# A change to a kernel

A Trainium2 kernel in raw Bass. Each change is traced through the code before it is run; then its result is given, and at the end why.

## The inputs

From the reference program:

~~~python
kernel_name = 'mk_flamingo_gated_d1_seqx_r4_4e4fe0'
~~~

The reference program's inputs, by name, type and shape:

~~~text
x: float32 [2, 1024, 256]
ctx_768: float32 [2, 64, 192]
g_xattn: float32 [1]
g_ffn: float32 [1]
L0_xattn_g_x: float32 [256]
L0_xattn_b_x: float32 [256]
L0_xattn_g_c: float32 [192]
L0_xattn_b_c: float32 [192]
L0_xattn_Wq: float32 [256, 1024]
L0_xattn_Wk: float32 [192, 1024]
L0_xattn_Wv: float32 [192, 1024]
L0_xattn_Wo: float32 [1024, 256]
L0_ffn_router_w: float32 [256, 8]
L0_ffn_router_b: float32 [8]
L0_ffn_w1: float32 [8, 256, 512]
L0_ffn_b1: float32 [8, 512]
L0_ffn_w2: float32 [8, 512, 256]
L0_ffn_b2: float32 [8, 256]
L0_ffn_sw1: float32 [2, 256, 512]
L0_ffn_sb1: float32 [2, 512]
L0_ffn_sw2: float32 [2, 512, 256]
L0_ffn_sb2: float32 [2, 256]
~~~

## The kernel

This version passes the check below. Parts that the changes do not touch are left out, as marked.

~~~python
import numpy as np
import concourse.bass as bass
from concourse import mybir
from contextlib import ExitStack
F32 = mybir.dt.float32
F32R = mybir.dt.float32r
I32 = mybir.dt.int32
U32 = mybir.dt.uint32
ALU = mybir.AluOpType
ACT = mybir.ActivationFunctionType
AX = mybir.AxisListType
P = 128
BATCH, SEQ, D = 2, 1024, 256
TOK = BATCH * SEQ
NT = TOK // P
TPB = SEQ // P
KD = D // P
H, DH, CTX, CDIM = 16, 64, 64, 192
NPAIR = H // 2
HJ = H * CTX
KC, CK = 2, CDIM // 2
E, S, HID = 8, 2, 512
HC = HID // P
SHC = S * HC
TOPK = 2
SLOT_TILES = TOK * TOPK // P + E - 1
SLOTS = SLOT_TILES * P
SUB = 256
TPS = SUB // P
NSUB = TOK // SUB
EARLY = 6
PAIRS = SHC // 2
BANK = 512
INNER = H * DH
EPS = 1e-5
SCALE = 1.0 / np.sqrt(DH)
# ... lines 37 to 44 stand in the diff
          router_w, router_b, w1, b1, w2, b2, sw1, sb1, sw2, sb2, out):
    st = ExitStack()
    with st:
        def sb(name, shape, dt=F32):
            return st.enter_context(nc.sbuf_tensor(name, shape, dt))
        def sem(name):
# ... lines 51 to 63 stand in the diff
        AT_W2 = AT_STEP + 2 * SUB * 2 + 2 * HT_WORDS
        END = AT_W2 + W_WORDS
# ... lines 66 to 70 left out
        def at_words(name, shape, word, dt=F32):
            return nc.alloc_sbuf_tensor_at(name, shape, dt, offset=origin + 4 * word)
# ... lines 73 to 79 stand in the diff
        VW = split("VW", [P, BATCH, NPAIR, D], AT_W + 2 * A_WORDS, AT_W + 3 * A_WORDS)
        w1_raw = at_words("w1_raw", [P, E, KD, HID], AT_W)
        w1_s = split("w1", [P, E, KD, HID], AT_W + W_WORDS, AT_W)
        w2_raw = at_words("w2_raw", [P, E, HC, D], AT_W2)
        w2_s = split("w2", [P, E, HC, D], AT_W2_HI, AT_W2)
# ... lines 85 to 92 left out
        def row_of(word, specs):
            got = []
# ... lines 95 to 99 left out
        (ctx_sb, cn, cnT, kbd, wqT), end = row_of(AT_W + 2 * A_WORDS, [
            ("ctx_sb", [P, CDIM], F32), ("cn", [P, CDIM], F32), ("cnT", [P, KC, P], F32),
            ("kbd", [P, NPAIR, BATCH, P], F32), ("wqT", [P, NPAIR, KD, P], F32)])
        assert end <= AT_W + 4 * A_WORDS
        (Eb0, Eb1, half_sum, zbuf, xn_raw, xn_hi, xn_lo, pt_hi, pt_lo, ybuf, yTb, vbd), scratch = row_of(AT_STEP, [
# ... lines 105 to 107 left out
            ("ybuf", [P, 2, D], F32), ("yTb", [P, 2, KD, P], F32), ("vbd", [P, NPAIR, BATCH, P], F32)])
# ... lines 109 to 118 stand in the diff
             ("iota_e_i", [P, E], I32), ("iota_tile_i", [P, NT], I32), ("iota_slot_i", [P, SLOT_TILES], I32),
             ("iota_e", [P, E], F32), ("iota_tile", [P, NT], F32), ("iota_slot", [P, SLOT_TILES], F32),
# ... lines 121 to 134 left out
        def shared_buffers(name, cols_at, stage_at):
            return (split(name + "_cols", [P, TPS, KD, P], cols_at, cols_at + KD * SUB),
                    at_words(name + "_stage", [P, 2, 2, SUB], stage_at),
# ... lines 138 to 150 stand in the diff
        gx_col, bx_col = (vec_col[:, SHC + i * KD:SHC + (i + 1) * KD] for i in range(2))
        gc_col, bc_col = (cvec_col[:, i * KC:(i + 1) * KC] for i in range(2))
# ... lines 153 to 158 left out
        tg = sb("tg", [P, 2])
        half_tg = sb("half_tg", [P, 1])
        minus_half = sb("minus_half", [P, NT])
        eps_col, warm = sb("eps_col", [P, 1]), sb("warm", [P, 1])
        stc, mvc, vec, rc = sb("stc", [P, 6]), sb("mvc", [P, 2]), sb("vec", [P, 1]), sb("rc", [P, 1])
# ... lines 164 to 172 stand in the diff
        ld_ctx, ld_cvec, ld_k, ld_v, ld_o, ld_small, ld_gate, ld_b2 = (
            sem(n) for n in ("ld_ctx", "ld_cvec", "ld_k", "ld_v", "ld_o", "ld_small", "ld_gate", "ld_b2"))
        NX, NQ = 4, 2
# ... lines 176 to 183 stand in the diff
        kv_zeroed, cvec_psum, cvec_ready, vec_psum, vec_ready, kv_psum, kv_ready, wqt_psum, wqt_ready = (
            sem(n) for n in ("kv_zeroed", "cvec_psum", "cvec_ready", "vec_psum", "vec_ready", "kv_psum", "kv_ready",
                             "wqt_psum", "wqt_ready"))
        fold_psum, fold_hi, fold_lo, vw_psum, vw_hi, vw_lo = (
            sem(n) for n in ("fold_psum", "fold_hi", "fold_lo", "vw_psum", "vw_hi", "vw_lo"))
        st1_ready, mv1_ready, r1_step, r1_ready, tg_ready, htg_ready = (
            sem(n) for n in ("st1_ready", "mv1_ready", "r1_step", "r1_ready", "tg_ready", "htg_ready"))
        z_ready, zt_psum, xn_raw_ready, xn_hi_ready, xn_ready, s_psum, max_ready, sub_ready, exp_ready = (
            sem(n) for n in ("z_ready", "zt_psum", "xn_raw_ready", "xn_hi_ready", "xn_ready", "s_psum", "max_ready",
                             "sub_ready", "exp_ready"))
        half_ready, sum_ready, rcp_ready, p_ready, pt_psum, pt_hi_ready, pt_lo_ready, o_psum = (
            sem(n) for n in ("half_ready", "sum_ready", "rcp_ready", "p_ready", "pt_psum", "pt_hi_ready", "pt_lo_ready",
                             "o_psum"))
        x1_ready, st2_ready, mv2_ready, ve2_ready, r2_ready, y_ready, y_kept = (
            sem(n) for n in ("x1_ready", "st2_ready", "mv2_ready", "ve2_ready", "r2_ready", "y_ready", "y_kept"))
        yt_psum, yt_ready, l_psum, l_ready, val_ready, idx_ready, top_kept = (
            sem(n) for n in ("yt_psum", "yt_ready", "l_psum", "l_ready", "val_ready", "idx_ready", "top_kept"))
        sw_hi_ready, sw_ready, w1_hi_ready, w1_ready, w2_hi_ready, w2_dve, w2_pool = (
            sem(n) for n in ("sw_hi_ready", "sw_ready", "w1_hi_ready", "w1_ready", "w2_hi_ready", "w2_dve", "w2_pool"))
        route, chosen_ready, count_psum, dif_ready, ex_ready, pos_ready, routed_all = (
            sem(n) for n in ("route", "chosen_ready", "count_psum", "dif_ready", "ex_ready", "pos_ready", "routed_all"))
        cols_hi, cols_ready, comb_ready, ct_psum, bias_hi, cur_ready, sh_psum, sh_raw, sh_hi, sh_lo, acc_psum, acc_free = (
# ... lines 206 to 223 stand in the diff
        def peeled(t):
# ... lines 225 to 235 left out
        def attention(eng, step, before={}):
# ... lines 237 to 243 left out
            for i in range(LOOP1, STEPS.stop):
                if i in before:
                    before[i]()
                step(i, i % 2, lambda t: 0 <= t < NT, i)
# ... lines 248 to 259 stand in the diff
        def turn_of(c):
            return c - len(LATER)
# ... lines 262 to 266 left out
        def experts(eng):
# ... lines 268 to 271 left out
        def routed(eng, step, before={}):
            for s in range(ROUTED0):
                if s in before:
                    before[s]()
                step(s, s % 2, s)
            with eng.Fori(0, (ROUTED1 - ROUTED0) // UNROLL) as j:
                for u in range(UNROLL):
                    step(j * UNROLL + (u + ROUTED0), (u + ROUTED0) % 2, u + ROUTED0)
# ... lines 280 to 287 stand in the diff
        def _(sp):
# ... lines 289 to 292 left out
            sp.dma_start(wk_sb[0:CK], Wk.rearrange("(k p) n -> p k n", p=CK)).then_inc(ld_k, 16)
            n = NT // NX
            sp.dma_start(xs_all[:, 0:n, :], x_rows[:, 0:n, :]).then_inc(ld_x[0], 16)
            sp.dma_start(wv_sb[0:CK], Wv.rearrange("(k p) n -> p k n", p=CK)).then_inc(ld_v, 16)
            for i in range(1, NX):
                sp.dma_start(xs_all[:, i * n:(i + 1) * n, :], x_rows[:, i * n:(i + 1) * n, :]).then_inc(ld_x[i], 16)
# ... lines 299 to 307 left out
            sp.wait_ge(rows_zeroed, 1)
            for n in range(COPIES):
# ... lines 310 to 351 stand in the diff
            nc.gpsimd.memset(eps_col[:, :], EPS).then_inc(consts_a, 1)
            nc.gpsimd.memset(ones[:, :], 1.0).then_inc(consts_a, 1)
            pool.wait_ge(consts_a, 3)
            nc.gpsimd.affine_select(out=ident[:, :], in_=ones[:, :], compare_op=ALU.is_equal, fill=0.0, base=0,
                                    pattern=[[-1, P]], channel_multiplier=1).then_inc(consts, 1)
            nc.gpsimd.affine_select(out=before[:, :], in_=ones[:, :], compare_op=ALU.is_gt, fill=0.0, base=0,
                                    pattern=[[1, P]], channel_multiplier=-1).then_inc(consts, 1)
            nc.gpsimd.memset(kbd[:, :, :, :], 0.0).then_inc(kv_zeroed, 1)
            pool.wait_ge(cmv_ready, 1)
            nc.gpsimd.tensor_scalar(vec[:, :], mvc[:, 1:2], EPS, None, ALU.add).then_inc(cve_ready, 1)
            pool.wait_ge(cve_ready, 1)
            nc.gpsimd.tensor_tensor(rc[:, :], vec[:, :], minus_half[:, 0:1], ALU.pow).then_inc(crc_ready, 1)
            nc.gpsimd.memset(vbd[:, :, :, :], 0.0).then_inc(kv_zeroed, 1)
# ... lines 365 to 379 stand in the diff
                nc.gpsimd.tensor_tensor(ra[:, g], ve1[:, g], minus_half[:, g], ALU.pow).then_inc(r1_step, 1)
                pool.wait_ge(r1_step, n + 2)
                nc.gpsimd.tensor_tensor(rq[:, g], ra[:, g], ra[:, g], ALU.mult).then_inc(r1_step, 1)
                pool.wait_ge(r1_step, n + 3)
                nc.gpsimd.tensor_tensor(rq[:, g], rq[:, g], mv1[:, g, 1], ALU.mult).then_inc(r1_step, 1)
                pool.wait_ge(r1_step, n + 4)
                nc.gpsimd.tensor_scalar(rq[:, g], rq[:, g], EPS, None, ALU.add).then_inc(r1_step, 1)
                pool.wait_ge(r1_step, n + 5)
                nc.gpsimd.tensor_tensor(rb[:, g], rq[:, g], minus_half[:, g], ALU.pow).then_inc(r1_step, 1)
# ... lines 389 to 397 stand in the diff
                q = 1 - par
# ... lines 399 to 429 left out
            def columns_rest(c):
                pool.wait_ge(cols_hi, c + 1)
                nc.gpsimd.tensor_tensor(cols_l[:, :, :, :], yT[:, c * TPS:(c + 1) * TPS, :, :],
                                        cols_h[:, :, :, :].bitcast(F32), ALU.subtract).then_inc(cols_ready, 1)
            attention(pool, step, {-1: lambda: twice(1), NT - 2: beside_last})
            for c in LATER:
                for j in range(PAIRS):
                    pool.wait_ge(sh_hi, c * PAIRS + j + 1)
                    pair = slice(2 * j, 2 * j + 2)
                    nc.gpsimd.tensor_tensor(hT_l[:, pair, :], stage[:, j % 2, :, :], hT_h[:, pair, :].bitcast(F32),
# ... lines 440 to 464 stand in the diff
                act.dma_start(cvec_rows[n * KC:(n + 1) * KC, :], v.rearrange("(k p) -> k p", p=CK)).then_inc(ld_cvec, 16)
            act.wait_ge(consts_a, 1)
            nc.scalar.activation(warm[:, :], minus_half[:, 0:1], ACT.Exp)
            at_row = 0
            for v, n in ((sb1.rearrange("s (m p) -> (s m) p", p=P), SHC), (g_x.rearrange("(k p) -> k p", p=P), KD),
                         (b_x.rearrange("(k p) -> k p", p=P), KD), (b1.rearrange("e (m p) -> (e m) p", p=P), E * HC)):
                act.dma_start(vec_rows[at_row:at_row + n, :], v).then_inc(ld_small, 16)
# ... lines 472 to 511 left out
            def step(i, par, has, fixed):
# ... lines 513 to 544 left out
                if has(i - 1):
# ... lines 546 to 548 left out
                    src = bank[7][:, 0:D].rearrange("p (k n) -> p k n", k=KD)
# ... lines 550 to 557 stand in the diff
                    nc.scalar.activation(sw_s[0][:, piece], sw_raw[:, piece], ACT.Copy).then_inc(sw_hi_ready, 1)
# ... lines 559 to 565 stand in the diff
                    if not (peeled(c) and c * PAIRS + j < 2):
                        act.wait_ge(sh_lo, c * PAIRS + (j - 1))
                    for u in range(2):
                        last = nc.scalar.activation(stage[:, j % 2, u, :], bank[2 + j][:, u * SUB:(u + 1) * SUB], ACT.Gelu,
                                                    bias=sb1_col[:, 2 * j + u:2 * j + u + 1])
# ... lines 571 to 576 stand in the diff
                act.wait_ge(yt_ready, TPS)
                columns(0, early)
# ... lines 579 to 583 left out
            columns(1, early)
# ... lines 585 to 625 stand in the diff
                else:
# ... lines 627 to 633 stand in the diff
                    act.wait_ge(ht_lo, s)
# ... lines 635 to 637 left out
                last.then_inc(ht_raw, 1)
# ... lines 639 to 650 stand in the diff
                shared(c, late)
        @block.tensor
        def _(pe):
            pe.wait_ge(consts, 2)
# ... lines 655 to 720 left out
            def step(i, par, has, fixed):
# ... lines 722 to 768 left out
                def output(parts, start, stop):
                    b = i // TPB
                    n = 0
                    for p_part, v_part in parts:
                        for c in range(NPAIR):
                            last = nc.tensor.matmul(bank[1][:, 0:D], p_part[:, c, :],
                                                    v_part[:, at(b), c, :].rearrange("p b n -> p (b n)"),
                                                    start=start and n == 0, stop=stop and n == NPAIR - 1)
                            n += 1
                    return last
# ... lines 779 to 894 left out
            def step(s, par, u):
# ... lines 896 to 921 left out
            expert, fetch = experts(pe)
# ... lines 923 to 937 left out
        def _(dve):
# ... lines 939 to 978 left out
            def values_rest(pieces):
                for n in pieces:
# ... lines 981 to 983 left out
                    nc.vector.tensor_tensor(VW[1][:, b, c:c + 2, :], bank[VW_BANKS[n]].rearrange("p (c n) -> p c n", c=2),
                                            VW[0][:, b, c:c + 2, :].bitcast(F32), ALU.subtract).then_inc(vw_lo, 1)
            def small_things():
                dve.wait_ge(ld_b2, (2 + 2 * COPIES) * 16)
                nc.vector.tensor_copy(bias_rows[:, :], b2_rows[:, :]).then_inc(b2_hi, 1)
                dve.wait_ge(b2_hi, 1)
                r = slice(2 * GAP, 3 * GAP)
# ... lines 991 to 997 stand in the diff
            def alone():
                dve.wait_ge(consts, 2)
            def step(i, par, has, fixed):
                q = 1 - par
                if has(i - 1):
                    dve.wait_ge(o_psum, i)
                    row = xs_all[:, at(i - 1), :].rearrange("p a d -> p (a d)")
                    nc.vector.scalar_tensor_tensor(row, bank[1][:, 0:D], tg[:, 0:1], row, ALU.mult, ALU.add
                                                   ).then_inc(x1_ready, 1)
# ... lines 1007 to 1031 left out
                if has(i + 1):
                    alone()
                    dve.wait_ge(half_ready, i + 2)
                    nc.vector.tensor_reduce(sm[:, q, :], half_sum[:, :, :], AX.X, ALU.add).then_inc(sum_ready, 1)
# ... lines 1036 to 1039 left out
                    dve.wait_ge(tg_ready, 1)
                if has(i - 1):
# ... lines 1042 to 1048 stand in the diff
                if has(i + 2):
                    alone()
                    dve.wait_ge(s_psum, i + 3)
                    scores = psum[:, (2 + 2 * par) * BANK:(4 + 2 * par) * BANK].rearrange("p (h j) -> p h j", h=H)
                    nc.vector.tensor_reduce(mx[:, par, :], scores, AX.X, ALU.max).then_inc(max_ready, 1)
                if has(i - 2):
# ... lines 1055 to 1057 left out
                    nc.vector.tensor_tensor(lg[:, par, :], bank[0][:, 0:E], rb_bc[:, :], ALU.add).then_inc(l_ready, 1)
# ... lines 1059 to 1073 left out
            def columns_rest(c, buffers):
                cols_h, cols_l = buffers[0]
                dve.wait_ge(cols_hi, c + 1)
                nc.vector.tensor_tensor(cols_l[:, :, :, :], yT[:, bass.ds(c * TPS, TPS), :, :],
                                        cols_h[:, :, :, :].bitcast(F32), ALU.subtract).then_inc(cols_ready, 1)
# ... lines 1079 to 1084 left out
            def bias_weights(c, with_later=False):
                for n, b in enumerate((c, c - DELAY) if with_later else (c,)):
                    last = nc.vector.tensor_copy(
                        comb_cur[:, n, :, :].rearrange("p t (n e) -> p t n e", n=COPIES)[:, :, :, 0:BIAS_ROWS],
                        comb[:, bass.ds(b * TPS, TPS), :].unsqueeze(2).broadcast_to([P, TPS, COPIES, BIAS_ROWS]))
                last.then_inc(comb_ready, 1)
# ... lines 1091 to 1119 left out
            nc.vector.tensor_tensor(chosen[:, :, :], oh[:, 0, :, :], oh[:, 1, :, :], ALU.add).then_inc(chosen_ready, 1)
# ... lines 1121 to 1125 left out
            link(nc.vector.tensor_tensor(prob[:, 1, :], ex[:, :], prob[:, 0, :], ALU.mult))
            for k in range(TOPK):
# ... lines 1128 to 1134 stand in the diff
            for t in range(TPS):
# ... lines 1136 to 1165 left out
            nc.vector.tensor_copy(pos[:, :, :], pos_f[:, :, :]).then_inc(pos_ready, 1)
# ... lines 1167 to 1173 left out
            def w2_rest(e):
# ... lines 1175 to 1218 stand in the diff
                dve.wait_ge(ht_hi, s + 1)
                nc.vector.tensor_tensor(hr_lo[:, par, :, :], hr[:, :, :], hr_hi[:, par, :, :].bitcast(F32), ALU.subtract
                                        ).then_inc(ht_lo, 1)
            def step(s, par, u):
                if not peeled(s) or s >= 2:
                    dve.wait_ge(ht_raw, s - 1)
                nc.vector.tensor_copy(b1_cur[:, par, :], b1_col[:, bass.ds(expert(u) * HC, HC)]).then_inc(b1_ready, 1)
                dve.wait_ge(h_psum, s + 1)
# ... lines 1227 to 1261 stand in the diff
def kernel(**inputs):
# ... lines 1263 to 1276 left out
~~~

## The check

Each version is built for the chip and then run in the instruction-level simulator with its race detector on. The run must end, and the outputs must be finite and agree with the reference within bounds. A version can fail by a data race, a semaphore race, a deadlock, NaN or inf, wrong values, a read of memory that it has not written, or a refusal by the build. The simulator fills memory that was never written with NaN and refuses most reads of bytes that still belong to an earlier tile.

## Change 1, to the kernel above

~~~diff
--- before.py
+++ after.py
@@ -37,8 +37,9 @@
 BIAS_ROWS = E + S
 GROUPS = ((0, 4), (4, 8), (8, NT))
 LEAD = 4
-ROW = D + 1 + E
-IN_RING = 4
+GROUP_OUT = 4
+TABLE_FIRST = 4
+NAME = 3
 COPIES = 3
 GAP = 32
 def build(nc, x, ctx, g_xattn, g_ffn, g_x, b_x, g_c, b_c, Wq, Wk, Wv, Wo,
@@ -51,13 +52,14 @@
             return st.enter_context(nc.semaphore(name))
         psum = st.enter_context(nc.psum_tensor("psum", [P, 8 * BANK], F32))
         bank = [psum[:, i * BANK:(i + 1) * BANK] for i in range(8)]
-        x_slot = nc.dram_tensor("x_slot", [SLOTS, ROW], F32, kind="Internal").ap()
-        y_acc = nc.dram_tensor("y_acc", [TOK + SLOTS, D], F32, kind="Internal").ap()
+        y_rows = nc.dram_tensor("y_rows", [TOK, D], F32, kind="Internal").ap()
+        names = nc.dram_tensor("names", [SLOTS, NAME], F32, kind="Internal").ap()
+        y_tok = nc.dram_tensor("y_tok", [TOPK * TOK + SLOTS, D], F32, kind="Internal").ap()
         HT_WORDS, W_WORDS, SW_WORDS = SHC * SUB, E * HC * D, S * KD * HID
         AT_X = 0
         AT_COLS = AT_X + NT * D
         AT_Y = AT_COLS + 2 * KD * SUB
-        AT_YT = AT_Y + NT * ROW
+        AT_YT = AT_Y + 2 * KC * INNER
         AT_W = AT_YT + KD * TOK
         AT_SW = AT_W + 2 * W_WORDS
         AT_STEP = AT_SW + 4 * SW_WORDS
@@ -73,7 +75,6 @@
         def split(name, shape, hi_word, lo_word):
             return (at_words(name + "_hi", shape, hi_word, F32R), at_words(name + "_lo", shape, lo_word, F32R))
         xs_all = at_words("xs_all", [P, NT, D], AT_X)
-        y_all = at_words("y_all", [P, NT, ROW], AT_Y)
         yT = at_words("yT", [P, NT, KD, P], AT_YT)
         A_WORDS = BATCH * KD * HJ
         A = split("A", [P, BATCH, KD, HJ], AT_W, AT_W + A_WORDS)
@@ -109,10 +110,10 @@
         Eb = (Eb0, Eb1)
         NVEC, NCVEC = SHC + 2 * KD + E * HC, 2 * KC
         PADT, PADE = NT // 2, E // 2
-        (zero_row, vec_rows, cvec_rows, b2_rows, st1, ones, before, iota_e_i, iota_tile_i, iota_slot_i,
+        (no_names, vec_rows, cvec_rows, b2_rows, st1, ones, before, iota_e_i, iota_tile_i, iota_slot_i,
          iota_e, iota_tile, iota_slot, oh, chosen, run_t0, run_t1, run_e0, run_e1, full_tile, tiles_e, start_e, tot, place, picked, pos_f, passed,
          emap_f, val, idx, prob, dif, ex, den, mv1, ve1, ra, rq, rb, r1, mx, sm, rinv, lg, v8, i8), end = row_of(scratch, [
-             ("zero_row", [P, ROW], F32), ("vec_rows", [NVEC, P], F32), ("cvec_rows", [NCVEC, CK], F32),
+             ("no_names", [P, SLOT_TILES, NAME], F32), ("vec_rows", [NVEC, P], F32), ("cvec_rows", [NCVEC, CK], F32),
              ("b2_rows", [COPIES * GAP, D], F32),
              ("st1", [P, NT, 6], F32), ("ones", [P, P], F32),
              ("before", [P, P], F32),
@@ -138,13 +139,13 @@
                     split(name + "_hT", [P, SHC, SUB], stage_at + 4 * SUB, stage_at + 4 * SUB + HT_WORDS))
         early = shared_buffers("early", AT_COLS, AT_STEP)
         late = shared_buffers("late", AT_W + W_WORDS, AT_W + W_WORDS + 2 * KD * SUB)
-        y_late = at_words("y_late", [P, NT - EARLY * TPS, D], AT_W)
-        assert (NT - EARLY * TPS) * D <= W_WORDS and 2 * KD * SUB + 4 * SUB + 2 * HT_WORDS <= W_WORDS
+        y_got = [at_words(f"y_got{i}", [P, NT, D], AT_W + i * NT * D) for i in range(2)]
+        assert 2 * NT * D <= W_WORDS and 2 * KD * SUB + 4 * SUB + 2 * HT_WORDS <= W_WORDS
         (xsl, xsT_hi, xsT_lo, hs, hr, hr_hi, hr_lo, ysl), end = row_of(AT_STEP, [
-            ("xsl", [P, 2, ROW], F32), ("xsT_hi", [P, KD, P], F32R), ("xsT_lo", [P, KD, P], F32R),
+            ("xsl", [P, 2, D], F32), ("xsT_hi", [P, KD, P], F32R), ("xsT_lo", [P, KD, P], F32R),
             ("hs", [P, HID], F32), ("hr", [P, HC, P], F32), ("hr_hi", [P, 2, HC, P], F32R),
             ("hr_lo", [P, 2, HC, P], F32R), ("ysl", [P, 2, D], F32)])
-        assert end <= AT_W2 and ROW <= 2 * SUB
+        assert end <= AT_W2
         ident = sb("ident", [P, P])
         vec_col, cvec_col = sb("vec_col", [P, NVEC]), sb("cvec_col", [CK, NCVEC])
         sb1_col = vec_col[:, 0:SHC]
@@ -164,9 +165,8 @@
         st2, mv2, ve2, r2 = sb("st2", [P, 2, 6]), sb("mv2", [P, 2, 2]), sb("ve2", [P, 2]), sb("r2", [P, 2])
         pos = sb("pos", [P, TOPK, NT], I32)
         emap = sb("emap", [P, SLOT_TILES], I32)
-        dest = sb("dest", [P, SLOT_TILES], I32)
-        spare = sb("spare", [P, SLOT_TILES], I32)
-        w_cur = sb("w_cur", [P, IN_RING])
+        named = sb("named", [P, TOPK, NT, NAME])
+        table = sb("table", [P, SLOT_TILES, NAME])
         comb = sb("comb", [P, NT, BIAS_ROWS])
         comb_cur = sb("comb_cur", [P, 2, TPS, COPIES * GAP])
         bias_w = sb("bias_w", [COPIES * GAP, 2, SUB], F32R)
@@ -176,8 +176,8 @@
         ld_q = [sem(f"ld_q{i}") for i in range(NQ)]
         ld_x = [sem(f"ld_x{i}") for i in range(NX)]
         ld_sw, ld_w1, ld_w2 = (sem(n) for n in ("ld_sw", "ld_w1", "ld_w2"))
-        consts, consts_a, counters, zeros_ready, zero_filled, rows_zeroed, b2_hi, b2_ready = (
-            sem(n) for n in ("consts", "consts_a", "counters", "zeros_ready", "zero_filled", "rows_zeroed", "b2_hi",
+        consts, consts_a, counters, zeros_ready, names_filled, rows_zeroed, b2_hi, b2_ready = (
+            sem(n) for n in ("consts", "consts_a", "counters", "zeros_ready", "names_filled", "rows_zeroed", "b2_hi",
                              "b2_ready"))
         cst_ready, cmv_ready, cve_ready, crc_ready, cn_ready, cnt_psum, cnt_ready = (
             sem(n) for n in ("cst_ready", "cmv_ready", "cve_ready", "crc_ready", "cn_ready", "cnt_psum", "cnt_ready"))
@@ -206,18 +206,20 @@
             sem(n) for n in ("cols_hi", "cols_ready", "comb_ready", "ct_psum", "bias_hi", "cur_ready", "sh_psum", "sh_raw",
                              "sh_hi", "sh_lo", "acc_psum", "acc_free"))
         names_ready, weights_kept, scattered = sem("names_ready"), sem("weights_kept"), sem("scattered")
+        table_loaded, pair_summed, summed = sem("table_loaded"), sem("pair_summed"), sem("summed")
+        got = [sem(f"got{i}") for i in range(NT // GROUP_OUT)]
         xsl_loaded = [sem(f"xsl_loaded{i}") for i in range(2)]
         xt_psum, xt_hi, xt_lo, b1_ready, h_psum, h_ready, ht_psum, ht_raw, ht_hi, ht_lo, ye_psum, ye_ready = (
             sem(n) for n in ("xt_psum", "xt_hi", "xt_lo", "b1_ready", "h_psum", "h_ready", "ht_psum", "ht_raw", "ht_hi",
                              "ht_lo", "ye_psum", "ye_ready"))
         y_stored = [sem(f"y_stored{i}") for i in range(2)]
-        base_stored, late_loaded, bias_psum = sem("base_stored"), sem("late_loaded"), sem("bias_psum")
+        bias_psum = sem("bias_psum")
         out_ready, out_stored = sem("out_ready"), sem("out_stored")
         x_rows = x.rearrange("b (t p) d -> p (b t) d", p=P)
         out_rows = out.rearrange("b (t p) d -> p (b t) d", p=P)
-        x_slot_tiles = x_slot.rearrange("(s p) d -> s p d", p=P)
-        y_acc_tiles = y_acc[0:TOK, :].rearrange("(t p) d -> p t d", p=P)
-        out_flat = out.rearrange("b t d -> (b t) d")
+        y_row_tiles = y_rows.rearrange("(t p) d -> t p d", p=P)
+        name_tiles = names.rearrange("(s p) c -> p s c", p=P)
+        y_tiles = [y_tok[i * TOK:(i + 1) * TOK, :].rearrange("(t p) d -> p t d", p=P) for i in range(TOPK)]
         block = st.enter_context(nc.Block())
         def at(t):
             return bass.ds(t, 1)
@@ -248,12 +250,12 @@
         SW_PIECES = LOOP1 - LOOP0
         SW_PIECE = 2 * SW_WORDS // SW_PIECES
         SPLIT = 2
-        W1_PER = 3
-        W1_REST = E - W1_PER * (EARLY - 2 - SPLIT)
-        W2_EARLY = (5, 6)
-        W2_LAST, W2_THEN = (7, 1, 2), (3, 4, 0)
-        W2_SPLIT = (*W2_EARLY, *W2_LAST, *W2_THEN)
-        W2_POOL, W2_DVE = (5, 6, 1, 3), (7, 2, 4, 0)
+        W1_HI = {1: (0, 1, 2), 2: (3, 4, 5, 6), 3: (7,)}
+        W2_HI = {3: (1, 2, 3), 4: (4, 5, 6), 5: (7,)}
+        W1_LO = {2: (0, 1, 2), 3: (3, 4, 5), 4: (6, 7)}
+        W2_LO = {4: (1,), 5: (2, 3, 4)}
+        W2_SPLIT = (1, 2, 3, 4, 5, 6, 7, 0)
+        W2_POOL, W2_DVE = (5, 6), (1, 2, 3, 4, 7, 0)
         LATER = (0, 1)
         DELAY = 3
         HALVES = (range(0, PAIRS // 2), range(PAIRS // 2, PAIRS))
@@ -280,8 +282,10 @@
             for s in range(ROUTED1, SLOT_TILES):
                 step(s, s % 2, s)
         LAST = NSUB - 1
-        BASE = ((0, (EARLY - 1) * TPS), ((EARLY - 1) * TPS, EARLY * TPS))
-        EARLY_ROWS = EARLY * TPS * P
+        GROUPS_OUT = (3, 0, 1, 2)
+        assert EARLY * TPS == 3 * GROUP_OUT
+        def group(g):
+            return slice(g * GROUP_OUT, (g + 1) * GROUP_OUT)
         def tiles_before(s, par):
             return (s // 2) * 16 if peeled(s) else (s - par) * 8
         @block.sync
@@ -310,42 +314,39 @@
                 sp.dma_start(b2_rows[n * GAP:n * GAP + E, :], b2).then_inc(ld_b2, 16)
                 sp.dma_start(b2_rows[n * GAP + E:n * GAP + BIAS_ROWS, :], sb2).then_inc(ld_b2, 16)
             sp.wait_ge(zeros_ready, 3)
-            sp.dma_start(x_slot_tiles.rearrange("s p d -> p s d"),
-                         zero_row[:, :].unsqueeze(1).broadcast_to([P, SLOT_TILES, ROW])).then_inc(zero_filled, 16)
-            sp.wait_ge(o_psum, NT)
+            sp.dma_start(names.rearrange("(p j) c -> p j c", p=P), no_names[:, :, :]).then_inc(names_filled, 16)
+            def keep_y(t):
+                sp.wait_ge(y_ready, t + 1)
+                sp.dma_start(y_row_tiles[t], ybuf[:, t % 2, :]).then_inc(y_kept, 16)
+            for t in range(NT - 4):
+                keep_y(t)
+            sp.wait_ge(s_psum, NT)
             sp.dma_start(w1_raw[:, :, :, :], w1.rearrange("e (k p) n -> p e k n", p=P)).then_inc(ld_w1, 16)
+            for t in range(NT - 4, NT):
+                keep_y(t)
             sp.wait_ge(routed_all, 1)
             sp.wait_ge(pos_ready, 1)
-            sp.wait_ge(zero_filled, 16)
+            sp.wait_ge(names_filled, 16)
             sp.dma_start(w2_raw[:, :, :, :], w2.rearrange("e (m p) n -> p e m n", p=P)).then_inc(ld_w2, 16)
             sp.wait_ge(scattered, 16 * TOPK * NT)
-            for s in range(2):
-                sp.wait_ge(sh_lo, EARLY * PAIRS - 1 + s)
-                sp.dma_start(xsl[:, s, :], x_slot_tiles[s]).then_inc(xsl_loaded[s], 16)
-            def load(s, par):
-                sp.wait_ge(xt_lo, s - 1)
-                sp.dma_start(xsl[:, par, :], x_slot_tiles[at(s)].rearrange("a p d -> p (a d)")
-                             ).then_inc(xsl_loaded[par], 16)
-            def keep_base(first, end):
-                sp.dma_start(y_acc_tiles[:, first:end, :], xs_all[:, first:end, :]).then_inc(base_stored, 16)
-            keep_base(EARLY * TPS, NT)
-            for first, end in BASE:
-                sp.wait_ge(acc_free, end + 2)
-                keep_base(first, end)
-            with sp.Fori(0, (SLOT_TILES - 3) // 2) as j:
-                for u in range(2):
-                    load(j * 2 + (u + 2), u)
-            load(SLOT_TILES - 1, (SLOT_TILES - 1) % 2)
+            for first, end in ((0, TABLE_FIRST), (TABLE_FIRST, SLOT_TILES)):
+                sp.dma_start(table[:, first:end, :], name_tiles[:, first:end, :]).then_inc(table_loaded, 16)
             sp.wait_ge(ye_psum, SLOT_TILES)
             sp.wait_ge(y_stored[0], 16 * ((SLOT_TILES + 1) // 2))
             sp.wait_ge(y_stored[1], 16 * (SLOT_TILES // 2))
-            sp.dma_start(y_late[:, :, :], y_acc_tiles[:, EARLY * TPS:NT, :]).then_inc(late_loaded, 16)
-            sp.dma_start(out_flat[0:EARLY_ROWS, :].rearrange("(a n) d -> a (n d)", a=P),
-                         y_acc[0:EARLY_ROWS, :].rearrange("(a n) d -> a (n d)", a=P)).then_inc(out_stored, 16)
-            for t in range(EARLY * TPS, NT):
-                sp.wait_ge(out_ready, t - EARLY * TPS + 1)
-                sp.dma_start(out_rows[:, t, :], xs_all[:, t, :]).then_inc(out_stored, 16)
-            sp.wait_ge(out_stored, 16 * (1 + NT - EARLY * TPS))
+            for g in GROUPS_OUT:
+                for i in range(TOPK):
+                    sp.dma_start(y_got[i][:, group(g), :], y_tiles[i][:, group(g), :]).then_inc(got[g], 16)
+            def store_late(c):
+                for t in range(c * TPS, (c + 1) * TPS):
+                    sp.wait_ge(out_ready, t - EARLY * TPS + 1)
+                    sp.dma_start(out_rows[:, t, :], xs_all[:, t, :]).then_inc(out_stored, 16)
+            store_late(EARLY)
+            for n, g in enumerate(GROUPS_OUT[1:]):
+                sp.wait_ge(summed, n + 2)
+                sp.dma_start(out_rows[:, group(g), :], xs_all[:, group(g), :]).then_inc(out_stored, 16)
+            store_late(EARLY + 1)
+            sp.wait_ge(out_stored, 16 * (len(GROUPS_OUT) - 1 + NT - EARLY * TPS))
         @block.gpsimd
         def _(pool):
             nc.gpsimd.memset(minus_half[:, :], -0.5).then_inc(consts_a, 1)
@@ -365,15 +366,19 @@
             nc.gpsimd.iota(iota_e_i[:, :], [[1, E]], base=0, channel_multiplier=0).then_inc(counters, 1)
             nc.gpsimd.iota(iota_tile_i[:, :], [[P, NT]], base=0, channel_multiplier=0).then_inc(counters, 1)
             nc.gpsimd.iota(iota_slot_i[:, :], [[1, SLOT_TILES]], base=0, channel_multiplier=0).then_inc(counters, 1)
-            nc.gpsimd.iota(spare[:, :], [[P, SLOT_TILES]], base=TOK, channel_multiplier=1).then_inc(counters, 1)
+            for k in range(TOPK):
+                nc.gpsimd.iota(named[:, k, :, 0:1].bitcast(I32), [[P, NT], [1, 1]], base=0, channel_multiplier=1
+                               ).then_inc(names_ready, 1)
+                nc.gpsimd.iota(named[:, k, :, 1:2].bitcast(I32), [[P, NT], [1, 1]], base=k * TOK, channel_multiplier=1
+                               ).then_inc(names_ready, 1)
             nc.gpsimd.memset(comb_cur[:, :, :], 0.0).then_inc(counters, 1)
-            nc.gpsimd.memset(zero_row[:, 0:D], 0.0).then_inc(zeros_ready, 1)
-            nc.gpsimd.memset(zero_row[:, D + 1:], 0.0).then_inc(zeros_ready, 1)
-            nc.gpsimd.iota(zero_row[:, D:D + 1].bitcast(I32), [[1, 1]], base=TOK + SLOTS, channel_multiplier=0
-                           ).then_inc(zeros_ready, 1)
-            def twice(group):
-                first, end = GROUPS[group]
-                g, n = slice(first, end), group * 6
+            nc.gpsimd.memset(no_names[:, :, 0:1], 0.0).then_inc(zeros_ready, 1)
+            nc.gpsimd.memset(no_names[:, :, 2:3], 0.0).then_inc(zeros_ready, 1)
+            nc.gpsimd.iota(no_names[:, :, 1:2].bitcast(I32), [[1, SLOT_TILES], [1, 1]], base=TOPK * TOK,
+                           channel_multiplier=SLOT_TILES).then_inc(zeros_ready, 1)
+            def twice(n_group):
+                first, end = GROUPS[n_group]
+                g, n = slice(first, end), n_group * 6
                 pool.wait_ge(mv1_ready, end)
                 nc.gpsimd.tensor_scalar(ve1[:, g], mv1[:, g, 1], EPS, None, ALU.add).then_inc(r1_step, 1)
                 pool.wait_ge(r1_step, n + 1)
@@ -389,9 +394,6 @@
                 pool.wait_ge(r1_step, n + 6)
                 nc.gpsimd.tensor_tensor(r1[:, g], ra[:, g], rb[:, g], ALU.mult).then_inc(r1_ready, 1)
             def beside_last():
-                pool.wait_ge(kv_psum, 4)
-                nc.gpsimd.iota(y_all[:, :, D:D + 1].bitcast(I32), [[P, NT], [1, 1]], base=0, channel_multiplier=1
-                               ).then_inc(names_ready, 1)
                 columns_rest(0)
             twice(0)
             def step(i, par, has, fixed):
@@ -440,25 +442,41 @@
                                             ALU.subtract).then_inc(sh_lo, 1)
                 columns_rest(c + 1)
             pool.wait_ge(pos_ready, 1)
-            pool.wait_ge(y_kept, NT)
-            pool.wait_ge(zero_filled, 16)
-            pool.wait_ge(names_ready, 1)
+            pool.wait_ge(names_filled, 16)
+            pool.wait_ge(names_ready, 2 * TOPK)
             pool.wait_ge(weights_kept, 1)
             for k in range(TOPK):
                 for t in range(NT):
-                    nc.gpsimd.indirect_dma_start(x_slot, bass.IndirectOffsetOnAxis(ap=pos[:, k, t:t + 1], axis=0),
-                                                 y_all[:, t, :], None).then_inc(scattered, 16)
+                    nc.gpsimd.indirect_dma_start(names, bass.IndirectOffsetOnAxis(ap=pos[:, k, t:t + 1], axis=0),
+                                                 named[:, k, t, :], None).then_inc(scattered, 16)
+            def gather(s):
+                if s < 2:
+                    pool.wait_ge(table_loaded, 32)
+                if s >= 2:
+                    pool.wait_ge(xt_psum, s - 1)
+                nc.gpsimd.indirect_dma_start(xsl[:, s % 2, :], None, y_rows,
+                                             bass.IndirectOffsetOnAxis(ap=table[:, s, 0:1].bitcast(I32), axis=0)
+                                             ).then_inc(xsl_loaded[s % 2], 16)
+            def scatter(s):
+                pool.wait_ge(ye_ready, s + 1)
+                nc.gpsimd.indirect_dma_start(y_tok, bass.IndirectOffsetOnAxis(ap=table[:, s, 1:2].bitcast(I32), axis=0),
+                                             ysl[:, s % 2, :], None).then_inc(y_stored[s % 2], 16)
+            pool.wait_ge(y_kept, 16 * NT)
+            pool.wait_ge(sh_lo, EARLY * PAIRS - 1)
+            gather(0)
+            pool.wait_ge(sh_lo, EARLY * PAIRS)
+            gather(1)
             for e in W2_POOL:
                 pool.wait_ge(w2_hi_ready, W2_SPLIT.index(e) + 1)
                 nc.gpsimd.tensor_tensor(w2_s[1][:, e, :, :], w2_raw[:, e, :, :], w2_s[0][:, e, :, :].bitcast(F32),
                                         ALU.subtract).then_inc(w2_pool, 1)
-            pool.wait_ge(base_stored, 16 * (1 + len(BASE)))
             for s in range(SLOT_TILES):
-                pool.wait_ge(ye_ready, s + 1)
-                if s:
-                    pool.wait_ge(y_stored[(s - 1) % 2], 16 * ((s + 1) // 2))
-                nc.gpsimd.indirect_dma_start(y_acc, bass.IndirectOffsetOnAxis(ap=dest[:, s:s + 1], axis=0),
-                                             ysl[:, s % 2, :], None, compute_op=ALU.add).then_inc(y_stored[s % 2], 16)
+                if s + 2 < SLOT_TILES:
+                    gather(s + 2)
+                if s >= 3:
+                    scatter(s - 3)
+            for s in range(SLOT_TILES - 3, SLOT_TILES):
+                scatter(s)
         @block.scalar
         def _(act):
             for n, v in enumerate((g_c, b_c)):
@@ -550,8 +568,6 @@
                     nc.scalar.activation(yTb[:, q, :, :], src, ACT.Copy)
                     nc.scalar.activation(yT[:, at(i - 1), :, :].rearrange("p a k n -> p (a k) n"), src, ACT.Copy
                                          ).then_inc(yt_ready, 1)
-                    nc.scalar.activation(y_all[:, at(i - 1), 0:D].rearrange("p a d -> p (a d)"), ybuf[:, q, :], ACT.Copy
-                                         ).then_inc(y_kept, 1)
                 if fixed is None:
                     act.wait_ge(ld_sw, 32)
                     piece = bass.ds((i - LOOP0) * SW_PIECE, SW_PIECE)
@@ -559,7 +575,18 @@
             def columns(c, buffers):
                 nc.scalar.activation(buffers[0][0][:, :, :, :], yT[:, bass.ds(c * TPS, TPS), :, :], ACT.Copy
                                      ).then_inc(cols_hi, 1)
-            def shared(c, buffers, pairs=range(PAIRS)):
+            def w1_copy(e):
+                if e == 0:
+                    act.wait_ge(ld_w1, 16)
+                nc.scalar.activation(w1_s[0][:, e, :, :], w1_raw[:, e, :, :], ACT.Copy).then_inc(w1_hi_ready, 1)
+            W2_FREE = {1: 0, 2: 0, 3: 0, 4: 0, 5: 2, 6: 4, 7: 6, 0: 6}
+            def w2_copy(e):
+                if e == W2_SPLIT[0]:
+                    act.wait_ge(ld_w2, 16)
+                if W2_FREE[e]:
+                    act.wait_ge(cols_ready, W2_FREE[e])
+                nc.scalar.activation(w2_s[0][:, e, :, :], w2_raw[:, e, :, :], ACT.Copy).then_inc(w2_hi_ready, 1)
+            def shared(c, buffers, pairs=range(PAIRS), copies=()):
                 _, stage, (hT_h, _) = buffers
                 for j in pairs:
                     act.wait_ge(sh_psum, c * PAIRS + (j + 1))
@@ -571,6 +598,8 @@
                     last.then_inc(sh_raw, 1)
                     act.wait_ge(sh_raw, c * PAIRS + (j + 1))
                     nc.scalar.activation(hT_h[:, 2 * j:2 * j + 2, :], stage[:, j % 2, :, :], ACT.Copy).then_inc(sh_hi, 1)
+                    if j < len(copies):
+                        copies[j]()
             def warm_gelu():
                 nc.scalar.activation(warm[:, :], minus_half[:, 0:1], ACT.Gelu)
             def first_columns():
@@ -585,41 +614,25 @@
             act.wait_ge(dif_ready, 1)
             nc.scalar.activation(ex[:, :], dif[:, :], ACT.Exp).then_inc(ex_ready, 1)
             warm_gelu()
-            shared(1, early)
-            columns(2, early)
-            def w1_round(experts):
-                for e in experts:
-                    nc.scalar.activation(w1_s[0][:, at(e), :, :], w1_raw[:, at(e), :, :], ACT.Copy
-                                         ).then_inc(w1_hi_ready, 1)
-            def w2_round(e):
-                nc.scalar.activation(w2_s[0][:, e, :, :], w2_raw[:, e, :, :], ACT.Copy).then_inc(w2_hi_ready, 1)
-            act.wait_ge(ld_w1, 16)
-            with act.Fori(SPLIT, EARLY - 2) as c:
-                shared(c, early)
-                columns(c + 1, early)
-                w1_round((c - SPLIT) * W1_PER + n for n in range(W1_PER))
-            shared(EARLY - 2, early)
-            columns(EARLY - 1, early)
-            w1_round(range(E - W1_REST, E))
-            act.wait_ge(ld_w2, 16)
-            act.wait_ge(cols_ready, EARLY - 1)
-            for e in W2_EARLY:
-                w2_round(e)
-            shared(EARLY - 1, early)
-            act.wait_ge(cols_ready, EARLY)
-            act.wait_ge(scattered, 16 * TOPK * NT)
-            for e in W2_LAST:
-                w2_round(e)
+            def copies(c):
+                return ([lambda e=e: w1_copy(e) for e in W1_HI.get(c, ())]
+                        + [lambda e=e: w2_copy(e) for e in W2_HI.get(c, ())])
+            act.wait_ge(o_psum, NT)
+            for c in range(1, EARLY):
+                shared(c, early, copies=copies(c))
+                if c + 1 < EARLY:
+                    columns(c + 1, early)
+            w2_copy(0)
             def turned(s, par):
                 act.wait_ge(xt_psum, s + 1)
                 nc.scalar.activation(xsT_hi[:, :, :], bank[par][:, 0:D].rearrange("p (k n) -> p k n", k=KD), ACT.Copy
                                      ).then_inc(xt_hi, 1)
-            def output(s, par, ring):
+            def output(s, par):
                 act.wait_ge(ye_psum, s + 1)
                 if not peeled(s) or s >= 2:
                     act.wait_ge(y_stored[par], tiles_before(s, par))
                 nc.scalar.activation(ysl[:, par, :], bank[6 + par][:, 0:D], ACT.Identity,
-                                     scale=w_cur[:, ring:ring + 1]).then_inc(ye_ready, 1)
+                                     scale=table[:, at(s), 2:3].rearrange("p a c -> p (a c)")).then_inc(ye_ready, 1)
             def step(s, par, u):
                 if not peeled(s) or s + 1 < SLOT_TILES:
                     turned(s + 1, 1 - par)
@@ -627,7 +640,7 @@
                     act.wait_ge(h_psum, SLOT_TILES)
                     columns(EARLY, late)
                 if not peeled(s) or s >= 2:
-                    output(s - 2, par, (u - 2) % IN_RING)
+                    output(s - 2, par)
                 act.wait_ge(ht_psum, s + 1)
                 act.wait_ge(b1_ready, s + 1)
                 if not peeled(s) or s >= 1:
@@ -639,12 +652,11 @@
                 act.wait_ge(ht_raw, s + 1)
                 nc.scalar.activation(hr_hi[:, par, :, :], hr[:, :, :], ACT.Copy).then_inc(ht_hi, 1)
             act.wait_ge(sh_lo, EARLY * PAIRS)
+            act.wait_ge(table_loaded, 32)
             turned(0, 0)
-            for e in W2_THEN:
-                w2_round(e)
             routed(act, step)
             for s in (SLOT_TILES - 2, SLOT_TILES - 1):
-                output(s, s % 2, s % IN_RING)
+                output(s, s % 2)
             shared(EARLY, late)
             for c in range(EARLY + 1, NSUB):
                 columns(c, late)
@@ -991,7 +1003,7 @@
                 nc.vector.tensor_tensor(bias_rows[r, :], b2_rows[r, :], bias_rows[r, :].bitcast(F32), ALU.subtract
                                         ).then_inc(b2_ready, 1)
                 nc.vector.tensor_scalar(half_tg[:, :], tg[:, 1:2], 1.0 / S, None, ALU.mult).then_inc(htg_ready, 1)
-                dve.wait_ge(counters, 5)
+                dve.wait_ge(counters, 4)
                 nc.vector.tensor_copy(iota_e[:, :], iota_e_i[:, :]).then_inc(htg_ready, 1)
                 nc.vector.tensor_copy(iota_tile[:, :], iota_tile_i[:, :]).then_inc(htg_ready, 1)
                 nc.vector.tensor_copy(iota_slot[:, :], iota_slot_i[:, :]).then_inc(htg_ready, 1)
@@ -1042,7 +1054,7 @@
                     dve.wait_ge(r2_ready, i)
                     if fixed is None or i >= 3:
                         dve.wait_ge(yt_psum, i - 2)
-                        dve.wait_ge(y_kept, i - 2)
+                        dve.wait_ge(y_kept, (i - 2) * 16)
                     row = xs_all[:, at(i - 1), :].rearrange("p a d -> p (a d)")
                     nc.vector.tensor_scalar(ybuf[:, q, :], row, mv2[:, q, 0:1], r2[:, q:q + 1], ALU.subtract, ALU.mult
                                             ).then_inc(y_ready, 1)
@@ -1128,7 +1140,8 @@
                 link(nc.vector.tensor_tensor(ohp[:, k, :, :], oh[:, k, :, :],
                                              prob[:, k, :].unsqueeze(2).broadcast_to([P, NT, E]), ALU.mult))
             link(nc.vector.tensor_tensor(place[:, :, :], ohp[:, 0, :, :], ohp[:, 1, :, :], ALU.add))
-            nc.vector.tensor_scalar(y_all[:, :, D + 1:], place[:, :, :], tg[:, 1:2], None, ALU.mult
+            dve.wait_ge(names_ready, 2 * TOPK)
+            nc.vector.tensor_scalar(named[:, :, :, 2], prob[:, :, :], tg[:, 1:2], None, ALU.mult
                                     ).then_inc(weights_kept, 1)
             link(nc.vector.memset(comb[:, :, :], 1.0))
             link(nc.vector.tensor_scalar(comb[:, :, 0:E], place[:, :, :], float(S), None, ALU.mult))
@@ -1175,44 +1188,39 @@
                 dve.wait_ge(w2_hi_ready, W2_SPLIT.index(e) + 1)
                 nc.vector.tensor_tensor(w2_s[1][:, e, :, :], w2_raw[:, e, :, :], w2_s[0][:, e, :, :].bitcast(F32),
                                         ALU.subtract).then_inc(w2_dve, 1)
-            def hidden_rests(c, buffers, before={}, with_later=False):
+            def w1_rest(e):
+                dve.wait_ge(w1_hi_ready, e + 1)
+                nc.vector.tensor_tensor(w1_s[1][:, e, :, :], w1_raw[:, e, :, :], w1_s[0][:, e, :, :].bitcast(F32),
+                                        ALU.subtract).then_inc(w1_ready, 1)
+            def hidden_rests(c, buffers, with_later=False, rests=()):
                 for j in range(PAIRS):
-                    if j in before:
-                        before[j]()
                     hidden_rest(c, j, buffers)
                     if j == 1:
                         bias_split(c, 2 if with_later else 1)
+                    if j < len(rests):
+                        rests[j]()
                 if with_later:
                     add_later(c)
-            def w1_rests(experts, before):
-                for n, e in enumerate(experts):
-                    dve.wait_ge(w1_hi_ready, before + (n + 1))
-                    nc.vector.tensor_tensor(w1_s[1][:, at(e), :, :], w1_raw[:, at(e), :, :],
-                                            w1_s[0][:, at(e), :, :].bitcast(F32), ALU.subtract).then_inc(w1_ready, 1)
+            def rests(c):
+                return ([lambda e=e: w1_rest(e) for e in W1_LO.get(c, ())]
+                        + [lambda e=e: w2_rest(e) for e in W2_LO.get(c, ())])
             def add_step(c):
                 for t in range(TPS):
                     add_shared(c, t, acc_free)
             bias_weights(SPLIT)
-            hidden_rests(SPLIT, early)
+            hidden_rests(SPLIT, early, rests=rests(SPLIT))
             columns_rest(SPLIT + 1, early)
-            with dve.Fori(DELAY, DELAY + len(LATER)) as c:
+            for c in range(DELAY, DELAY + len(LATER)):
                 bias_weights(c, with_later=True)
-                first = (c - DELAY) * W1_PER
-                w1_rests([first + n for n in range(W1_PER)], first)
                 add_step(c - 1)
-                hidden_rests(c, early, with_later=True)
+                hidden_rests(c, early, with_later=True, rests=rests(c))
                 columns_rest(c + 1, early)
             bias_weights(EARLY - 1)
-            w1_rests(range(E - W1_REST, E), E - W1_REST)
             add_step(EARLY - 2)
-            hidden_rests(EARLY - 1, early)
+            hidden_rests(EARLY - 1, early, rests=rests(EARLY - 1))
             bias_weights(EARLY)
-            w2_rest(W2_DVE[0])
-            def turned(s, par, u):
+            def turned(s, par):
                 dve.wait_ge(xt_hi, s + 1)
-                ring = u % IN_RING
-                nc.vector.tensor_tensor(dest[:, at(s)], xsl[:, par, D:D + 1].bitcast(I32), spare[:, at(s)], ALU.min)
-                nc.vector.tensor_copy(w_cur[:, ring:ring + 1], xsl[:, par, bass.ds(expert(u) + (D + 1), 1)])
                 nc.vector.tensor_tensor(xsT_lo[:, :, :], bank[par][:, 0:D].rearrange("p (k n) -> p k n", k=KD),
                                         xsT_hi[:, :, :].bitcast(F32), ALU.subtract).then_inc(xt_lo, 1)
             def hidden_left(s, par):
@@ -1227,35 +1235,42 @@
                 nc.vector.tensor_copy(hs[:, :], bank[2 + par][:, :]).then_inc(h_ready, 1)
                 if not peeled(s) or s + 1 < SLOT_TILES:
                     fetch(s + 1, u + 1)
-                    turned(s + 1, 1 - par, u + 1)
+                    turned(s + 1, 1 - par)
                 if not peeled(s) or s >= 1:
                     hidden_left(s - 1, 1 - par)
                 if peeled(s) and s + 1 == SLOT_TILES:
                     columns_rest(EARLY, late)
             expert, fetch = experts(dve)
             fetch(0, 0)
-            turned(0, 0, 0)
-            w2_rest(W2_DVE[1])
+            turned(0, 0)
+            w2_rest(7)
             add_step(EARLY - 1)
-            routed(dve, step, {1: lambda: w2_rest(W2_DVE[2]), 2: lambda: w2_rest(W2_DVE[3])})
+            routed(dve, step, {1: lambda: w2_rest(0)})
             hidden_left(SLOT_TILES - 1, (SLOT_TILES - 1) % 2)
+            def add_got(n):
+                g = GROUPS_OUT[n]
+                dve.wait_ge(got[g], 16 * TOPK)
+                nc.vector.tensor_tensor(y_got[0][:, group(g), :], y_got[0][:, group(g), :], y_got[1][:, group(g), :],
+                                        ALU.add).then_inc(pair_summed, 1)
+                dve.wait_ge(pair_summed, n + 1)
+                nc.vector.tensor_tensor(xs_all[:, group(g), :], xs_all[:, group(g), :], y_got[0][:, group(g), :],
+                                        ALU.add).then_inc(summed, 1)
             def add_last(c):
-                if c == EARLY:
-                    dve.wait_ge(late_loaded, 16)
                 for t in range(TPS):
                     dve.wait_ge(acc_psum, c * TPS + (t + 1))
                     nc.vector.scalar_tensor_tensor(xs_all[:, c * TPS + t, :], bank[6 + t][:, 0:D], half_tg[:, 0:1],
-                                                   y_late[:, (c - EARLY) * TPS + t, :], ALU.mult, ALU.add)\
-                        .then_inc(out_ready, 1)
+                                                   xs_all[:, c * TPS + t, :], ALU.mult, ALU.add).then_inc(out_ready, 1)
                 if c < LAST:
                     dve.wait_ge(out_ready, (c - EARLY + 1) * TPS)
                     dve.sem_inc(acc_free, TPS)
-            for c in range(EARLY, NSUB):
-                hidden_rests(c, late)
-                if c < LAST:
-                    bias_weights(c + 1)
-                    columns_rest(c + 1, late)
-                add_last(c)
+            hidden_rests(EARLY, late)
+            bias_weights(LAST)
+            columns_rest(LAST, late)
+            add_got(0)
+            dve.wait_ge(summed, 1)
+            add_last(EARLY)
+            hidden_rests(LAST, late, rests=[lambda: add_got(1), lambda: add_got(2), lambda: add_got(3)])
+            add_last(LAST)
 _INS = ['x', 'ctx_768', 'g_xattn', 'g_ffn', 'L0_xattn_g_x', 'L0_xattn_b_x', 'L0_xattn_g_c', 'L0_xattn_b_c', 'L0_xattn_Wq',
         'L0_xattn_Wk', 'L0_xattn_Wv', 'L0_xattn_Wo', 'L0_ffn_router_w', 'L0_ffn_router_b', 'L0_ffn_w1', 'L0_ffn_b1',
         'L0_ffn_w2', 'L0_ffn_b2', 'L0_ffn_sw1', 'L0_ffn_sb1', 'L0_ffn_sw2', 'L0_ffn_sb2']
~~~

### Trace

1. Hunks in order.
- Constants: `ROW`, `IN_RING` go; `GROUP_OUT`, `TABLE_FIRST`, `NAME` come.
- DRAM: `x_slot`, `y_acc` become `y_rows`, `names`, `y_tok`; `AT_YT` moves to `AT_Y + 2 * KC * INNER`.
- `y_all` is removed, `zero_row` becomes `no_names`, `y_late` becomes `y_got`, and `xsl` narrows to D.
- `dest`, `spare`, `w_cur` become `named`, `table`; semaphores `table_loaded`, `pair_summed`, `summed`, `got` are added.
- The tables for w1/w2 splitting are rewritten, and output groups are added.
- SP stores `ybuf` per tile on `y_kept`, loads w1 after `s_psum`, then loads the table and sums.
- Pool scatters names, gathers rows and scatters results.
- ACT drops its `y_all` copy and interleaves the weight copies.
- DVE waits `y_kept` in 16s, writes `named`, interleaves the rests and adds the gathered rows.

2. Space and overlays. HT_WORDS is 2048, W_WORDS is 8192 and KD*TOK is 4096. The new AT_Y region is 2*2*1024 = 4096 words, against 16*265 = 4240 before, so that region shrinks. `y_got` takes 2*16*256 = 8192 words, equal to W_WORDS, so its assert holds. It lies on `w1_lo`, and its loads follow `sp.wait_ge(ye_psum, SLOT_TILES)`, when PE has finished every expert tile.

3. Earlier w1 load: does it overwrite A? A_WORDS is 2*2*1024 = 4096, and A hi and lo fill AT_W to AT_W+8192, exactly `w1_raw`. A's use as the folded score operand is in left-out lines; `sp.wait_ge(s_psum, NT)` follows all scores. `w1_hi` lies on VW, whose last readers are the `output` matmuls, and ACT adds `act.wait_ge(o_psum, NT)` before any copy. Both halves are covered.

4. w2 copies: do they meet live columns? The definition of `AT_W2_HI` is left out. `W2_FREE` fits a base at AT_COLS: expert 0 on the early columns, 1 to 4 on AT_Y, 5 to 7 on yT chunks 0 to 5, two chunks each. Waits of 2, 4 and 6 on `cols_ready` match that. `w2_copy(0)` comes after `shared(5)`, which waited for `sh_psum` 24. This is consistent, though it rests on an unseen base. The split order 1..7,0 agrees with `W2_HI`, and the w1 lists count 8 copies and 8 rests.

5. Name table. Pool fills columns 0 and 1 (four increments), and DVE waits `names_ready` 4 and writes column 2 from `prob`. Pool scatters after `names_filled` 16, `names_ready` 4 and `weights_kept` 1. Padding targets are TOPK*TOK + p*SLOT_TILES + j, all distinct and below TOPK*TOK + SLOTS. Padding gathers row 0, which was written. SP reads `names` after `scattered` reaches its total. Both table loads share one semaphore, but every wait is for the total, 32, so it is unambiguous.

6. Gather and scatter ring. gather(0) waits `sh_lo` 23; `xsl` is 512 words and lies wholly in stage buffer 0, last used by pair 2 of chunk 5, so 23 is enough. gather(2) waits `xt_psum` 1 and gather(5) waits 4, so the slot's former tile has been transposed. The first scatter comes after gather(5). ACT's output(2) runs in step 4 and needs `y_stored[0]` of 16, from scatter(0). gather(5) needs only tile 3 transposed, which `turned(3)` in step 2 already demanded, so no cycle appears. The last three scatters are issued after the loop. `xsl_loaded` and `y_stored` are split by parity, and each parity's next DMA is issued only behind consumption of the former one.

7. Output sums. `got[g]` receives exactly two DMAs and is waited at 32. `pair_summed` n+1 separates the two additions. SP waits `summed` 2, 3 and 4 for groups 0 to 2, and `summed` 1 precedes `add_last(EARLY)` on DVE. The last chunk uses group 3 as well. `out_stored` totals 3+4 = 7 DMAs, matching its final wait.

8. The new use of `y_kept`. Before, ACT raised it by one after its own copy. Now SP does
`sp.wait_ge(y_ready, t + 1)`
`sp.dma_start(y_row_tiles[t], ybuf[:, t % 2, :]).then_inc(y_kept, 16)`
and DVE guards the reuse of `ybuf` with
`dve.wait_ge(y_kept, (i - 2) * 16)`.
Is only one DMA in flight at that wait?
At i=3 DVE writes tile 2 into slot 0, so tile 0's store must be complete; the wait is for 16. But step 2 already raised `y_ready` to 2, so SP may have issued tile 1's store, and SP has no wait on `y_kept` between them. Tiles 0 and 1 can then both be in flight on one semaphore.
At i=9 the wait is for 112, with seven stores (0..6) needed; store 7 is already issuable from `y_ready` 8. At i=16 the wait is for 224 with store 14 possibly in flight.

9. Does a rule close it? The Trainium skill's page on DMA states that completion is not FIFO per issuing engine, and that when two DMAs in flight share one semaphore a wait for the earlier one can be filled by the later one's engine increments; it asks for one semaphore per in-flight slot. Here the wait for 16 can be met by part of tile 0's sixteen and part of tile 1's. The intermediate DVE waits on `x1_ready` or `r2_ready` say nothing about tile 0's store. No printed line orders store t after the completion of store t-1. So different increments can meet the wait, and the overwrite of `ybuf` that rests on it is unguarded too.

10. Second suspicion: the tail of `y_kept`. DVE's last such wait, at i=16, covers 14 stores. SP then issues the w2 load after `routed_all`, `pos_ready` and `names_filled`, none shown to follow stores 14 and 15. `ybuf` sits in the scratch from AT_STEP, and `w2_raw` begins at AT_STEP+5120. Whether they overlap depends on shapes in the left-out lines, so this is a possible data race that cannot be settled here. Pool's `y_kept` 256 wait is a total and sound, but it does not guard SP.

11. New operands. `Identity` scale is a [P, 1] fp32 column of `table`; the gather index is a bitcast I32 [P, 1]; the `named` product has SBUF inputs and output. ACT waits `table_loaded` 32 before its first use. Nothing there looks illegal.

12. Weighing. The partial waits on `y_kept`, beginning at step 3 of the attention loop, are met first and recur every step. Actual timing would probably leave values right, since a step is longer than a small store, but a race detector judges ordering rather than timing. The possible w2 overlap comes much later. The forecast is a semaphore race on `y_kept`.

Verdict before the run: it fails with a semaphore race (chance of passing: 24 in 100).

### Result

The version failed with a semaphore race.

~~~text
SemaphoreRace: DVE (I-5626) waits for semaphore $176 y_kept >= 16, which can be met by SP (I-180) (incremented it to 16) and also by SP (I-182) (incremented it to 32): on hardware the wait may pass after either.
~~~

## Trying a fix

Steps 8 and 9 found it: DVE I-5626 is the `y_kept` wait at 16; SP I-180 and I-182, raising it to 16 and 32, are likely the stores of tiles 0 and 1. Each `ybuf` slot needs its own semaphore. For step 10's likely tail overlap, SP waits for both totals.

~~~diff
--- before.py
+++ after.py
@@ -195,6 +195,7 @@
             sem(n) for n in ("half_ready", "sum_ready", "rcp_ready", "p_ready", "pt_psum", "pt_hi_ready", "pt_lo_ready",
                              "o_psum"))
-        x1_ready, st2_ready, mv2_ready, ve2_ready, r2_ready, y_ready, y_kept = (
-            sem(n) for n in ("x1_ready", "st2_ready", "mv2_ready", "ve2_ready", "r2_ready", "y_ready", "y_kept"))
+        x1_ready, st2_ready, mv2_ready, ve2_ready, r2_ready, y_ready = (
+            sem(n) for n in ("x1_ready", "st2_ready", "mv2_ready", "ve2_ready", "r2_ready", "y_ready"))
+        y_kept = [sem(f"y_kept{i}") for i in range(2)]
         yt_psum, yt_ready, l_psum, l_ready, val_ready, idx_ready, top_kept = (
             sem(n) for n in ("yt_psum", "yt_ready", "l_psum", "l_ready", "val_ready", "idx_ready", "top_kept"))
@@ -318,5 +319,5 @@
             def keep_y(t):
                 sp.wait_ge(y_ready, t + 1)
-                sp.dma_start(y_row_tiles[t], ybuf[:, t % 2, :]).then_inc(y_kept, 16)
+                sp.dma_start(y_row_tiles[t], ybuf[:, t % 2, :]).then_inc(y_kept[t % 2], 16)
             for t in range(NT - 4):
                 keep_y(t)
@@ -328,4 +329,6 @@
             sp.wait_ge(pos_ready, 1)
             sp.wait_ge(names_filled, 16)
+            for kept in y_kept:
+                sp.wait_ge(kept, 8 * NT)
             sp.dma_start(w2_raw[:, :, :, :], w2.rearrange("e (m p) n -> p e m n", p=P)).then_inc(ld_w2, 16)
             sp.wait_ge(scattered, 16 * TOPK * NT)
@@ -462,5 +465,6 @@
                 nc.gpsimd.indirect_dma_start(y_tok, bass.IndirectOffsetOnAxis(ap=table[:, s, 1:2].bitcast(I32), axis=0),
                                              ysl[:, s % 2, :], None).then_inc(y_stored[s % 2], 16)
-            pool.wait_ge(y_kept, 16 * NT)
+            for kept in y_kept:
+                pool.wait_ge(kept, 8 * NT)
             pool.wait_ge(sh_lo, EARLY * PAIRS - 1)
             gather(0)
@@ -1055,5 +1059,5 @@
                     if fixed is None or i >= 3:
                         dve.wait_ge(yt_psum, i - 2)
-                        dve.wait_ge(y_kept, (i - 2) * 16)
+                        dve.wait_ge(y_kept[q], (i - (1 + q)) * 8)
                     row = xs_all[:, at(i - 1), :].rearrange("p a d -> p (a d)")
                     nc.vector.tensor_scalar(ybuf[:, q, :], row, mv2[:, q, 0:1], r2[:, q:q + 1], ALU.subtract, ALU.mult
~~~

Step i overwrites slot q, last stored by tile i-3, and (i-(1+q))*8 gives 16 at steps 3 and 4 and 112 at step 16. Store t is issued behind `y_ready` t+1, which follows the wait for store t-2, so each slot has one store in flight. Both final totals are 128. The new SP waits close no cycle. One more semaphore is used. Unseen weight counts and overlays, hidden by the first message, remain the main risk. Chance of passing: 72 in 100.

The patched version passed the check.

The run confirms that one semaphore per `ybuf` slot removes the reported race; the patched version was not run on a chip. The patch cures it and keeps the stores to `y_rows`. The two SP waits of `8 * NT` rest on a guess at left-out scratch shapes. They may be more order than needed, giving up overlap of the w2 load with the last stores.

## Why change 1 failed

The rule comes from the Trainium skill's DMA page: two DMAs in flight on one semaphore let engine completions of the later one fill the count of the earlier, so the page asks for one semaphore per in-flight slot. Store 1 is issued behind `y_ready` 2 alone, so its increments are ordered neither after DVE's wait for 16 nor after the increments of store 0 that this wait counts.

Before the change ACT raised the count by one at the end of each of its copies, which one engine completes in order.

A chip could be harmed: DVE could overwrite `ybuf` while store 0 is still reading it, leaving wrong rows in `y_rows` (not run).

The trace in hindsight. Steps 8 and 9 decided it, and they hold: each partial wait they list has one further store issuable on the same semaphore.

Step 1 is wrong in one detail, that SP "loads the table and sums": SP loads the table and the two `y_got` addends and stores the results, while the additions are DVE's in `add_got`, as step 7 has it.

Step 4 rested on the unseen `AT_W2_HI`, and step 3 partly on left-out lines for A. Step 12's remark that values would probably stay right is a guess, not run.

Step 10's doubt about `w2_raw` over `ybuf` stays open in the printed lines. The patched version holds that load behind both `y_kept` totals, so its pass does not show whether the two tiles overlap or whether the load needed the waits.

To carry over. When a buffer's release moves from an engine's copy to DMA stores, check at each partial wait whether a store that it does not count can be issued on the same semaphore before the wait has passed and before the counted stores have completed. If so, give each buffer slot its own semaphore, or order that store after the wait or after the counted completions.
